# Final normalisation phase: pair-index loads merged two groups at a time, output stores moved from the scalar queue to the sync queue

A Trainium2 kernel in raw Bass, reviewed for correctness before it was run.

## The reference

~~~python
import numpy as np
import jax
import jax.numpy as jnp
def _softmax(x, axis=-1):
    return jax.nn.softmax(x, axis=axis)
def _gelu(x):
    return jax.nn.gelu(x, approximate=True)
def _silu(x):
    return jax.nn.silu(x)
def _sigmoid(x):
    return jax.nn.sigmoid(x)
def _layernorm(x, axis=-1, eps=1e-05):
    m = jnp.mean(x, axis=axis, keepdims=True)
    v = jnp.var(x, axis=axis, keepdims=True)
    return (x - m) / jnp.sqrt(v + eps)
def _scatter_add(tgt, idx, src, axis=0):
    return tgt.at[idx].add(src)
def _segment_sum(src, seg, n):
    return jax.ops.segment_sum(src, seg, n)
kernel_name = 'mk_gnn_resnorm_d1_gnn_r32_f652a3'
def setup_inputs(seed: int=0):
    np.random.seed(seed)
    _w = jnp.asarray
    def _rec_inputs():
        import jax
        import jax.numpy as jnp
        _gk = jax.random.key(seed)
        x = -0.0005121 + 1.001 * jax.random.normal(jax.random.fold_in(_gk, 1), (50000, 64), jnp.float32)
        src = jax.random.randint(jax.random.fold_in(_gk, 2), (50000,), 0, 50000, jnp.int32)
        dst = jnp.minimum((50000 * jax.random.uniform(jax.random.fold_in(_gk, 3), (50000,)) ** 2.0).astype(jnp.int32), 49999)
        _o = jnp.argsort(dst, stable=True)
        src = src[_o]
        dst = dst[_o]
        return (x, src, dst)
    x, src, dst = _rec_inputs()
    def _L0_gnn_setup():
        import jax, jax.numpy as jnp
        import numpy as np
        N = 50000
        E = 25000
        D = 64
        L = 3
        def _edge_conv(x, src, dst, w1, bb1, w2, bb2):
            xi = x[dst]
            xj = x[src]
            m = jnp.concatenate([xi, xj - xi], axis=-1)
            h = jax.nn.relu(m @ w1 + bb1) @ w2 + bb2
            agg = jax.ops.segment_sum(h, dst, num_segments=N)
            cnt = jax.ops.segment_sum(jnp.ones((dst.shape[0],), h.dtype), dst, num_segments=N)
            return agg / jnp.maximum(cnt, 1.0)[:, None]
        key = jax.random.key(seed)
        k_x, k_e, k_w1, k_w2 = jax.random.split(key, 4)
        s = 0.05
        x = jax.random.normal(k_x, (N, D), jnp.float32)
        edge_index = jax.random.randint(k_e, (2, E), 0, N)
        W1 = jax.random.normal(k_w1, (L, 2 * D, 4 * D), jnp.float32) * s
        b1 = jnp.zeros((L, 4 * D), jnp.float32)
        W2 = jax.random.normal(k_w2, (L, 4 * D, D), jnp.float32) * s
        b2 = jnp.zeros((L, D), jnp.float32)
        return {'x': x, 'edge_index': edge_index, 'W1': W1, 'b1': b1, 'W2': W2, 'b2': b2}
    _L0_gnn_all = _L0_gnn_setup()
    _L0_gnn_in = {k: v for k, v in _L0_gnn_all.items() if k in ('W1', 'b1', 'W2', 'b2')}
    del _L0_gnn_all
    return {'x': x, 'src': src, 'dst': dst, 'L0_gnn_W1': _L0_gnn_in['W1'], 'L0_gnn_b1': _L0_gnn_in['b1'], 'L0_gnn_W2': _L0_gnn_in['W2'], 'L0_gnn_b2': _L0_gnn_in['b2']}
def reference(x, src, dst, L0_gnn_W1, L0_gnn_b1, L0_gnn_W2, L0_gnn_b2):
    import jax
    import jax.numpy as jnp
    def _L0_gnn_ref(x, edge_index, W1, b1, W2, b2):
        import jax, jax.numpy as jnp
        import numpy as np
        N = 50000
        E = 25000
        D = 64
        L = 3
        def _edge_conv(x, src, dst, w1, bb1, w2, bb2):
            xi = x[dst]
            xj = x[src]
            m = jnp.concatenate([xi, xj - xi], axis=-1)
            h = jax.nn.relu(m @ w1 + bb1) @ w2 + bb2
            agg = jax.ops.segment_sum(h, dst, num_segments=N)
            cnt = jax.ops.segment_sum(jnp.ones((dst.shape[0],), h.dtype), dst, num_segments=N)
            return agg / jnp.maximum(cnt, 1.0)[:, None]
        src = edge_index[0]
        dst = edge_index[1]
        for l in range(L):
            x = _edge_conv(x, src, dst, W1[l], b1[l], W2[l], b2[l])
            if l < L - 1:
                x = jax.nn.relu(x)
        return x
    edge_index = jnp.stack([src, dst])
    x = _layernorm(x + _L0_gnn_ref(x, edge_index, L0_gnn_W1, L0_gnn_b1, L0_gnn_W2, L0_gnn_b2), axis=-1)
    return x
_drawn_inputs = setup_inputs
def setup_inputs(seed=0):
    import zlib
    import numpy as np
    out = dict(_drawn_inputs(seed))
    spreads = {'L0_gnn_b1': (0.0, 0.1), 'L0_gnn_b2': (0.0, 0.1)}
    factors = {'L0_gnn_W1': 2.722}
    for name, (base, spread) in spreads.items():
        noise = np.random.default_rng([zlib.crc32(name.encode()), seed]).standard_normal(out[name].shape)
        drawn = base * np.exp(spread * noise) if base else spread * noise
        out[name] = jnp.asarray(drawn.astype(out[name].dtype))
    for name, factor in factors.items():
        out[name] = (out[name] * factor).astype(out[name].dtype)
    return out
~~~

## The kernel before

This version passed the check below.

Parts that the change does not touch are left out, as marked.

~~~python
from contextlib import ExitStack
import concourse.bass as bass
from concourse import mybir
F32 = mybir.dt.float32
BF16 = mybir.dt.bfloat16
I32 = mybir.dt.int32
I16 = mybir.dt.int16
U8 = mybir.dt.uint8
ALU = mybir.AluOpType
ACT = mybir.ActivationFunctionType
AX = mybir.AxisListType
P = 128
N = 50000
E = 50000
D = 64
HID = 256
HH = HID // P
L = 3
T = 4
G = T * P
NG = -(-max(N, E) // G)
R = NG * G
ZERO_ROW = R
W = D + 2
PITCH = 2 * D + 2
COUNT = D
SLOTS = 4
EPS = 1e-5
XT_SLOTS = 7
XT_ROUNDS = NG // XT_SLOTS
CHUNK = R // XT_ROUNDS
OH = 8
OH_ROUNDS = NG * T // OH
def uses(k):
    return -(-(NG - k) // SLOTS)
def program(nc, x, src, dst, dst_next, dst_prev, dst_line, dst_line_back, w1, b1, w2, b2, out):
    ctx = ExitStack()
    with ctx:
        def sb(name, shape, dt=F32):
            return ctx.enter_context(nc.sbuf_tensor(name, shape, dt))
        def ps(name, shape):
            return ctx.enter_context(nc.psum_tensor(name, shape, F32))
        def sem(name):
            return ctx.enter_context(nc.semaphore(name))
        def sems(name, n):
            return [sem(f"{name}{k}") for k in range(n)]
        node_table = nc.dram_tensor("node_table", [R, W], F32).ap()
        xi_rows = nc.dram_tensor("xi_rows", [R, D], F32).ap()
        edge_rows = [nc.dram_tensor(f"edge_rows{l}", [R + 1, D if l < L - 1 else 2 * D], F32).ap() for l in range(L)]
        goes_on = nc.dram_tensor("goes_on", [2, R], U8).ap()
        def by_group(table):
            return table[0:R, :].rearrange("(g p t) d -> g p (t d)", p=P, t=T)
        ident = sb("ident", [P, P])
        before = sb("before", [P, NG])
        iota_lo = sb("iota_lo", [P, G], I16)
        iota_hi = sb("iota_hi", [P, NG])
        w1_sb = sb("w1_sb", [P, L, HID])
        w1b_low = sb("w1b_low", [D, L, HID])
        w2_sb = sb("w2_sb", [P, L, HH, D + 1])
        b1_sb = sb("b1_sb", [P, L * HH])
        b2_sb = sb("b2_sb", [D + 1, L])
        eps = sb("eps", [P, 1])
        src_i = sb("src_i", [P, NG * T], I32)
        dst_i = sb("dst_i", [P, NG * T], I32)
        dst_row = sb("dst_row", [P, NG * T], I32)
# ... lines 66 to 78 left out
        made_all = sb("made_all", [P, SLOTS * T * 2 * D])
        made = [made_all[:, k * T * 2 * D:(k + 1) * T * 2 * D] for k in range(SLOTS)]
        oh_lo = made_all[:, :].bitcast(BF16).rearrange("p (a t g) -> p a t g", a=2, t=OH // 2)
        zeros16 = sb("zeros16", [P, G], BF16)
# ... lines 83 to 90 left out
        before_scale = sb("before_scale", [P, NG * 2])
        pair_row = sb("pair_row", [P, NG * 2], I32)
        xt = [sb(f"xt{k}", [P, T, W]) for k in range(XT_SLOTS)]
        idx = [sb(f"idx{k}", [P, T], I32) for k in range(SLOTS)]
        rows = [sb(f"rows{k}", [P, T, PITCH]) for k in range(SLOTS)]
        flat = [r[:, :, :].rearrange("p t w -> p (t w)") for r in rows]
# ... lines 97 to 110 left out
        back_ps = ps("back_ps", [P, T, P])
        count_ps = hidden_ps[0][0:NG, 0, :]
        prefix_ps = hidden_ps[0][0:NG, 1, 0:1]
        facts_ps = [bank.rearrange("p (t h) -> p t h", t=T)[:, :, 0:NG] for bank in
                    (hidden_ps[1][:, 0, :], hidden_ps[1][:, 1, :], feat_ps[0][:, :], feat_ps[1][:, :])]
        dst_in = sem("dst_in")
        edges_in = sem("edges_in")
        weights_in = sem("weights_in")
        zero_row_in = sem("zero_row_in")
        constants = sem("constants")
        index_made = sem("index_made")
        parts_cut = sem("parts_cut")
        parts_made = sem("parts_made")
        weights_made = sem("weights_made")
        zeros_made = sem("zeros_made")
        onehot_made = sem("onehot_made")
        onehot_used = sem("onehot_used")
        counted = sem("counted")
        totals_made = sem("totals_made")
        prefixed = sem("prefixed")
        upto_step = sem("upto_step")
        facts_turned = sem("facts_turned")
        place_made = sem("place_made")
        facts_made = sem("facts_made")
        xt_loaded = sems("xt_loaded", XT_SLOTS)
        xt_filled = sem("xt_filled")
        xt_stored = sems("xt_stored", XT_SLOTS)
        line_in = sem("line_in")
        line_compared = sem("line_compared")
        line_stored = sem("line_stored")
        runs_in = sem("runs_in")
        run_end_made = sem("run_end_made")
        idx_loaded = sems("idx_loaded", SLOTS)
        pairs_loaded = sems("pairs_loaded", 2 * SLOTS)
        gathered = sems("gathered", SLOTS)
        near_loaded = sems("near_loaded", SLOTS)
        xi_stored = sems("xi_stored", SLOTS)
        turned = sem("turned")
        places_kept = sem("places_kept")
        feat_copied = sem("feat_copied")
        feat_filled = sem("feat_filled")
        hidden_made = sem("hidden_made")
        hidden_kept = sem("hidden_kept")
        value_made = sem("value_made")
        value_kept = sem("value_kept")
        summed = sem("summed")
        half_back = sem("half_back")
        back = sem("back")
        inv_step = sem("inv_step")
        rows_made = sem("rows_made")
        made_stored = sems("made_stored", SLOTS)
        behind_row_in = sem("behind_row_in")
        carried = sem("carried")
        behind_made = sem("behind_made")
        first_made = sem("first_made")
        pairs_added = sem("pairs_added")
        centred = sem("centred")
        cen_made = sem("cen_made")
        squared = sem("squared")
        root_made = sem("root_made")
        inv_made = sem("inv_made")
        passed = {e.engine: sem(name) for name, e in
                  (("passed_pool", nc.gpsimd), ("passed_sp", nc.sync), ("passed_dve", nc.vector), ("passed_pe", nc.tensor))}
        block = ctx.enter_context(nc.Block())
        def wait(eng, semaphore, value):
            if not isinstance(value, int) or value > 0:
                eng.wait_ge(semaphore, value)
        def exists(n):
            return not isinstance(n, int) or 0 <= n < NG
        def over_groups(eng, step, lag=0, first=1, size=SLOTS):
            for i in range(first):
                for k in range(size):
                    step(i, k)
            with eng.Fori(first, NG // size) as i:
                for k in range(size):
                    step(i, k)
            for n in range(NG // size * size, NG + lag):
                step(n // size, n % size)
        def wait_alone(eng, semaphore, value):
            wait(eng, semaphore, value)
            if not isinstance(value, int):
                eng.sem_inc(passed[eng.engine], 1)
        def slot_of(k, lag):
            return (k - lag) % SLOTS
        def slot_uses(i, k, lag):
            return i if k >= lag else i - 1
        assert SLOTS == 4
        def place_of(l, n):
            return NG - 1 - n if l == 1 else n
        def cols(n):
            return bass.ds(n * T, T)
        def edge_range(l, n):
            return (same_run_back if l == 1 else same_run)[:, bass.ds(n * G, G)]
        def along(l, ap):
            return ap[:, ::-1] if l == 1 else ap
        @block.sync
        def _(sp):
            sp.dma_start(dst_i[:, :], dst).then_inc(dst_in, 16)
            for a, ap in enumerate((dst_line, dst_line_back)):
                sp.dma_start(line[:, a, :], bass.AP(ap.tensor, 0, [[G, NG], [1, G + 1]])).then_inc(line_in, 16)
            sp.wait_ge(index_made, 1)
            sp.wait_ge(edges_in, 48)
            def first(i, k):
                n = i * SLOTS + k
                if exists(n):
                    wait(sp, xi_stored[k], 16 * i)
                    sp.dma_start(idx[k][:, :], dst_row[:, cols(n)]).then_inc(idx_loaded[k], 16)
                if exists(n - 2):
                    s = slot_of(k, 2)
                    sp.wait_ge(gathered[s], 16 * T * (slot_uses(i, k, 2) + 1))
                    if isinstance(n, int) and n - 2 + SLOTS >= NG:
                        sp.dma_start(idx[s][:, :], src_i[:, cols(s)]).then_inc(idx_loaded[s], 16)
                    sp.dma_start(by_group(xi_rows)[bass.ds(n - 2, 1), :, :].rearrange("a p (t d) -> p (a t) d", t=T),
                                 rows[s][:, :, 0:D]).then_inc(xi_stored[s], 16)
            over_groups(sp, first, lag=2)
            for l in range(L):
                near = by_group(xi_rows if l == 0 else edge_rows[l - 1])
                index = (src_i, end_of, start_of)[l]
                def load_index(i, k):
                    sp.dma_start(idx[k][:, :], index[:, cols(place_of(l, i * SLOTS + k))]).then_inc(idx_loaded[k], 16)
                def load_near(i, k):
                    sp.dma_start(rows[k][:, :, 0:D],
                                 near[bass.ds(place_of(l, i * SLOTS + k), 1), :, :].rearrange("a p (t d) -> p (a t) d", t=T))\
                        .then_inc(near_loaded[k], 16)
                if l == 0:
                    for k in range(SLOTS):
                        sp.wait_ge(xi_stored[k], 16 * uses(k))
                else:
                    if l == 1:
                        sp.wait_ge(places_kept, NG)
                    sp.wait_ge(turned, l * NG)
                    for k in range(SLOTS):
                        load_index(0, k)
                    for k in range(SLOTS):
                        sp.wait_ge(made_stored[k], 16 * uses(k) * l)
                for k in range(SLOTS):
                    load_near(0, k)
                if l == 1:
                    sp.dma_start(same_run[COUNT:COUNT + 1, G:R + G], same_run[COUNT + 1:COUNT + 2, G:R + G])\
                        .then_inc(behind_row_in, 16)
                def load(i, k):
                    if isinstance(i, int) and i == 0:
                        return
                    n = i * SLOTS + k
                    wait_alone(sp, turned, l * NG + n - SLOTS + 1)
                    if l == 0:
                        wait_alone(sp, places_kept, n - SLOTS + 1)
                    load_index(i, k)
                    load_near(i, k)
                over_groups(sp, load)
            def load_pair(i, k):
                n = i * 2 * SLOTS + k
                s, half = k % SLOTS, k // SLOTS
                wait(sp, pairs_added, 2 * (n - 2 * SLOTS + 1))
                if exists(n - SLOTS):
                    sp.dma_start(flat[s][:, T * D:2 * T * D], by_group(x)[bass.ds(n - SLOTS, 1), :, :].rearrange("a p n -> p (a n)"))\
                        .then_inc(near_loaded[s], 16)
                if exists(n):
                    sp.dma_start(idx[s][:, 2 * half:2 * half + 2], pair_row[:, bass.ds(n * 2, 2)]).then_inc(pairs_loaded[k], 16)
            sp.wait_ge(facts_made, 3)
            sp.wait_ge(turned, L * NG)
            over_groups(sp, load_pair, lag=SLOTS, size=2 * SLOTS)
            for k in range(SLOTS):
                sp.wait_ge(made_stored[k], 16 * uses(k) * (L + 1))
        @block.gpsimd
        def _(pool):
            pool.memset(w2_sb[:, :, :, :], 0.0)
            pool.memset(ident[:, :], 0.0)
            pool.memset(before[:, :], 1.0)
            pool.memset(eps[:, :], EPS)
            pool.memset(zeros16[:, :], 0.0)
            pool.iota(iota_lo[:, :], [[1, G]], base=0, channel_multiplier=0, allow_small_or_imprecise_dtypes=True)
            pool.iota(iota_hi[:, :], [[1, NG]], base=0, channel_multiplier=0, allow_small_or_imprecise_dtypes=True)
            pool.drain().then_inc(constants, 1)
            pool.affine_select(out=ident[:, :], in_=ident[:, :], compare_op=ALU.not_equal, fill=1.0,
                               base=0, pattern=[[-1, P]], channel_multiplier=1).then_inc(constants, 1)
            pool.affine_select(out=before[:, :], in_=before[:, :], compare_op=ALU.is_gt, fill=0.0,
                               base=0, pattern=[[1, NG]], channel_multiplier=-1).then_inc(constants, 1)
            def gather(table, turn, ready, places):
                last_row = pool.to_reg(table.shape[0] - 1)
                def step(i, k):
                    if isinstance(i, int) and i == 0:
                        ready(k)
                    wait_alone(pool, idx_loaded[k], 16 * (turn * uses(k) + i + 1))
                    for t in range(T):
                        pool.indirect_dma_start(
                            out=places(k, t), out_offset=None, in_=table,
                            in_offset=bass.IndirectOffsetOnAxis(ap=idx[k][:, t:t + 1], axis=0),
                            bounds_check=last_row).then_inc(gathered[k], 16)
                over_groups(pool, step)
            def gather_pairs(table):
                last_row = pool.to_reg(table.shape[0] - 1)
                def step(i, k):
                    n = i * 2 * SLOTS + k
                    s, half = k % SLOTS, k // SLOTS
                    if isinstance(n, int) and n == 0:
                        edges_ready(L - 1)(0)
                    wait_alone(pool, pairs_loaded[k], 16 * (i + 1))
                    if not isinstance(n, int) or n >= SLOTS:
                        wait_alone(pool, pairs_added, 2 * (n - SLOTS + 1))
                    for a in range(T // 2):
                        pool.indirect_dma_start(
                            out=flat[s][:, a * 2 * D:(a + 1) * 2 * D], out_offset=None, in_=table,
                            in_offset=bass.IndirectOffsetOnAxis(ap=idx[s][:, 2 * half + a:2 * half + a + 1], axis=0),
                            bounds_check=last_row).then_inc(gathered[s], 16)
                over_groups(pool, step, size=2 * SLOTS)
            def nothing(k):
                pass
            def nodes_ready(k):
                if k == 0:
                    for j in range(XT_SLOTS):
                        pool.wait_ge(xt_stored[j], 16 * XT_ROUNDS)
            def edges_ready(l):
                def ready(k):
                    if k == 0:
                        pool.wait_ge(zero_row_in, 16 * L)
                        for j in range(SLOTS):
                            pool.wait_ge(made_stored[j], 16 * uses(j) * (l + 1))
                return ready
            def near_half(k, t):
                return rows[k][:, t, 0:D]
            def far_half(k, t):
                return rows[k][:, t, D:2 * D]
            def far_half_and_places(k, t):
                return rows[k][:, t, D:D + W]
            gather(x, 0, nothing, near_half)
            gather(node_table, 1, nodes_ready, far_half_and_places)
            gather(edge_rows[0], 2, edges_ready(0), far_half)
            gather(edge_rows[1], 3, edges_ready(1), far_half)
            gather_pairs(edge_rows[2])
        @block.tensor
        def _(pe):
            pe.wait_ge(constants, 1)
            pe.matmul(count_ps, zeros16[:, 0:NG], zeros16[:, :], start=True, stop=False)
            with pe.Fori(0, OH_ROUNDS) as i:
                for h in range(2):
                    pe.wait_ge(onehot_made, i * 2 + h + 1)
# ... lines 348 to 361 left out
            for l in range(L):
                at = l * NG
                def stages(i, k):
                    n = i * SLOTS + k
                    if exists(n):
                        pe.wait_ge(gathered[k], 16 * T * ((l + 1) * uses(k) + i + 1))
                        pe.wait_ge(near_loaded[k], 16 * (l * uses(k) + i + 1))
                        wait(pe, feat_copied, at + n - 1)
                        if l:
# ... lines 371 to 374 left out
                    def first_half_back():
                        if l == L - 1 and exists(n - 4):
                            wait(pe, rows_made, at + n - 4)
                            wait_alone(pe, summed, at + n - 3)
                            for t in range(T):
                                last = pe.transpose(back_ps[:, t, 0:D], sums[k % 2][0:D, 1 + t:G + 1:T], ident[0:D, 0:D])
                            last.then_inc(half_back, 1)
                    draining = isinstance(n, int) and n > NG - 1
                    if not draining:
                        first_half_back()
                    if exists(n - 1):
                        b = (k - 1) % 2
                        pe.wait_ge(feat_copied, at + n)
# ... lines 388 to 393 left out
                    def sums_back():
                        if l < L - 1 and exists(n - 3):
                            wait(pe, rows_made, at + n - 3)
                            pe.wait_ge(summed, at + n - 2)
                            for t in range(T):
                                last = pe.transpose(back_ps[:, t, 0:D + 1], sums[(k - 3) % 2][0:D + 1, 1 + t:G + 1:T],
                                                    ident[0:D + 1, 0:D + 1])
                            last.then_inc(back, 1)
                        if l == L - 1 and exists(n - 4):
                            wait_alone(pe, half_back, n - 3)
                            wait_alone(pe, summed, at + n - 2)
# ... lines 405 to 407 left out
                    def second_product():
                        if exists(n - 2):
                            b = k % 2
                            width = D + 1 if l < L - 1 else D
# ... lines 412 to 421 left out
                    else:
                        sums_back()
                        second_product()
                over_groups(pe, stages, lag=3 if l < L - 1 else 4)
        @block.scalar
        def _(act):
# ... lines 428 to 440 left out
            def table(i):
                for k in range(XT_SLOTS):
                    wait(act, xt_stored[k], 16 * i)
                    act.dma_start(xt[k][:, :, 0:D],
                                  by_group(x)[bass.ds(i * XT_SLOTS + k, 1), :, :].rearrange("a p (t d) -> p (a t) d", t=T))\
                        .then_inc(xt_loaded[k], 16)
                if isinstance(i, int) and i == 0:
                    act.wait_ge(line_compared, 2)
                    for a in range(2):
                        act.dma_start(goes_on[a, :].rearrange("(h c) -> h c", c=G), line_on[:, a, :]).then_inc(line_stored, 16)
                    act.wait_ge(line_stored, 32)
                act.dma_start(same_run[0:D + 1, bass.ds(i * CHUNK, CHUNK)],
                              goes_on[0:1, bass.ds(i * CHUNK, CHUNK)].broadcast_to([D + 1, CHUNK])).then_inc(runs_in, 16)
                act.dma_start(same_run[D + 1:P, bass.ds(i * CHUNK + G, CHUNK)],
                              goes_on[0:1, bass.ds(i * CHUNK, CHUNK)].broadcast_to([P - D - 1, CHUNK])).then_inc(runs_in, 16)
                act.dma_start(same_run_back[:, bass.ds(i * CHUNK, CHUNK)],
                              goes_on[1:2, bass.ds(i * CHUNK, CHUNK)].broadcast_to([D + 1, CHUNK])).then_inc(runs_in, 16)
                if isinstance(i, int) and i == 0:
                    act.wait_ge(place_made, 2)
                for k in range(XT_SLOTS):
                    act.wait_ge(xt_loaded[k], 16 * (i + 1))
                    act.activation(xt[k][:, :, D:W].bitcast(I32).rearrange("p t a -> p a t"),
                                   place_t[:, :, bass.ds(i * XT_SLOTS + k, 1), :].rearrange("p a b t -> p a (b t)"),
                                   ACT.Copy).then_inc(xt_filled, 1)
                    act.wait_ge(xt_filled, i * XT_SLOTS + k + 1)
                    act.dma_start(node_table.rearrange("(g p t) d -> g p (t d)", p=P, t=T)[bass.ds(i * XT_SLOTS + k, 1), :, :]
                                  .rearrange("a p n -> p (a n)"),
                                  xt[k][:, :, :].rearrange("p t d -> p (t d)")).then_inc(xt_stored[k], 16)
# ... lines 469 to 471 left out
            for l in range(L):
                at = l * NG
                def stages(i, k):
                    n = i * SLOTS + k
                    if exists(n):
                        wait(act, hidden_made, 2 * (at + n - 1))
                        act.wait_ge(turned, at + n + 1)
                        p0 = D if l else 0
                        act.activation(feat[k % 2][p0:P, :], feat_ps[k % 2][p0:P, :], ACT.Copy)\
                            .then_inc(feat_copied, 1)
                    if exists(n - 1):
                        b = (k - 1) % 2
                        wait(act, value_made, at + n - 2)
# ... lines 485 to 488 left out
                    def keep_value():
                        if exists(n - 2):
                            b = k % 2
                            width = D + 1 if l < L - 1 else D
                            wait(act, summed, at + n - 3)
                            act.wait_ge(value_made, at + n - 1)
                            act.activation(value[b][0:width, :], value_ps[0:width, :], ACT.Identity,
                                           bias=b2_sb[0:width, l:l + 1]).then_inc(value_kept, 1)
                    draining = isinstance(n, int) and n > NG - 1
                    if draining:
                        keep_value()
                    if l == L - 1 and exists(n - 4):
                        wait(act, made_stored[k], 16 * (l * uses(k) + slot_uses(i, k, 4)))
                        act.wait_ge(back, at + n - 3)
                        act.activation(made[k][:, :], back_ps[:, :, :].rearrange("p t d -> p (t d)"), ACT.Copy)\
                            .then_inc(rows_made, 1)
                    if not draining:
                        keep_value()
                    lag = 3 if l < L - 1 else 4
                    if exists(n - lag):
                        s, width = slot_of(k, lag), edge_rows[l].shape[1]
                        act.wait_ge(rows_made, at + n - lag + 1)
                        act.dma_start(by_group(edge_rows[l])[bass.ds(place_of(l, n - lag), 1), :, :].rearrange("a p n -> p (a n)"),
                                      made[s][:, 0:T * width]).then_inc(made_stored[s], 16)
                over_groups(act, stages, lag=3 if l < L - 1 else 4)
            def norm(i, k):
                n = i * SLOTS + k
                if exists(n):
                    wait(act, inv_made, n - 3)
                    act.wait_ge(centred, n + 1)
                    for t in range(T):
                        wait(act, squared, T * n + t)
                        act.activation(sq[:, :], res[k][:, t, :], ACT.Square, bias=neg_mean[k][:, t:t + 1],
                                       accum_out=var[k][:, 0, t:t + 1]).then_inc(squared, 1)
                    act.wait_ge(squared, T * (n + 1))
                    act.activation(var[k][:, 1, :], var[k][:, 0, :], ACT.Sqrt, bias=eps[:, :], scale=1.0 / D)\
                        .then_inc(root_made, 1)
                if exists(n - 3):
                    s = slot_of(k, 3)
                    act.wait_ge(rows_made, L * NG + n - 2)
                    act.dma_start(by_group(out)[bass.ds(n - 3, 1), :, :].rearrange("a p n -> p (a n)"),
                                  made[s][:, 0:T * D]).then_inc(made_stored[s], 16)
            over_groups(act, norm, lag=3)
        @block.vector
        def _(dve):
            dve.memset(b2_sb[D:D + 1, :], 1.0).then_inc(weights_made, 1)
            dve.wait_ge(dst_in, 16)
            dve.tensor_scalar(dst_row[:, :], dst_i[:, :], N - 1, None, ALU.min).then_inc(index_made, 1)
            dve.tensor_scalar(hi_i[:, :], dst_i[:, :], 9, None, ALU.logical_shift_right).then_inc(parts_cut, 1)
            dve.tensor_scalar(lo_i[:, :], dst_i[:, :], G - 1, None, ALU.bitwise_and).then_inc(parts_cut, 1)
            dve.wait_ge(parts_cut, 2)
            dve.tensor_copy(hi[:, :], hi_i[:, :]).then_inc(parts_made, 1)
            dve.tensor_copy(lo[:, :], lo_i[:, :]).then_inc(parts_made, 1)
            dve.wait_ge(line_in, 32)
            for a in range(2):
                dve.tensor_tensor(line_on[:, a, :], line[:, a, 1:G + 1], line[:, a, 0:G], ALU.is_equal).then_inc(line_compared, 1)
            dve.wait_ge(edges_in, 48)
            for a in range(2):
                dve.tensor_tensor(run_end[:, a, :], dst_i[:, :], dst_nb[:, a, :], ALU.not_equal).then_inc(run_end_made, 1)
            dve.wait_ge(constants, 1)
            dve.wait_ge(parts_made, 2)
            q = OH // 2
            def onehot(i):
                for h in range(2):
                    wait(dve, onehot_used, i * 2 + h - 1)
                    dve.tensor_tensor(oh_hi[:, h, :, :], iota_hi[:, :].unsqueeze(1).broadcast_to([P, q, NG]),
                                      hi[:, bass.ds(i * OH + h * q, q)].unsqueeze(2).broadcast_to([P, q, NG]),
                                      ALU.is_equal)
                    for t in range(q):
                        last = dve.tensor_scalar(oh_lo[:, h, t, :], iota_lo[:, :], lo[:, bass.ds(i * OH + h * q + t, 1)],
                                                 None, ALU.is_ge)
                    last.then_inc(onehot_made, 1)
            onehot(0)
            with dve.Fori(1, OH_ROUNDS) as i:
                onehot(i)
            dve.wait_ge(counted, 1)
# ... lines 565 to 571 left out
            dve.wait_ge(upto_step, 3)
            for a, (first, off) in enumerate(((1, -1.0), (0, 0.0))):
                dve.scalar_tensor_tensor(facts[:, a, :], upto[:, first:first + G], off - ZERO_ROW, has[:, :],
                                         ALU.add, ALU.mult).then_inc(upto_step, 1)
            for a in range(2):
# ... lines 577 to 595 left out
            dve.tensor_copy(before_scale.rearrange("p (h t) -> p t h", t=2), facts_ps[3][:, 1:T:2, :])
            dve.tensor_scalar(pair_row.rearrange("p (h t) -> p t h", t=2), facts_ps[3][:, 0:T:2, :], float(ZERO_ROW), None,
                              ALU.add).then_inc(facts_made, 1)
            dve.wait_ge(weights_in, 16 * (2 + L + 2))
# ... lines 600 to 602 left out
            for l in range(L):
                at = l * NG
                def stages(i, k):
                    n = i * SLOTS + k
                    if exists(n) and l == 0:
                        dve.wait_ge(gathered[k], 16 * T * (uses(k) + i + 1))
                        dve.tensor_copy(end_of[:, cols(n)], rows[k][:, :, 2 * D].bitcast(I32))
                        dve.tensor_copy(start_of[:, cols(n)], rows[k][:, :, 2 * D + 1].bitcast(I32)).then_inc(places_kept, 1)
                    if exists(n) and l:
                        wait(dve, hidden_made, 2 * (at + n - 1))
                        dve.wait_ge(turned, at + n + 1)
                        wait(dve, feat_filled, at - NG + n)
                        carry = 0.0 if isinstance(n, int) and n == 0 else along(l, feat[(k - 1) % 2][0:D, :])[:, G - 1:G]
                        dve.tensor_tensor_scan(along(l, feat[k % 2][0:D, :]), edge_range(l, n)[0:D, :],
                                               along(l, feat_ps[k % 2][0:D, :]), carry, ALU.mult, ALU.add)\
                            .then_inc(feat_filled, 1)
                    if l < L - 1 and exists(n - 3):
                        b, s = (k - 3) % 2, slot_of(k, 3)
                        m = n - 3
                        g = place_of(l, m)
# ... lines 623 to 627 left out
                        dve.wait_ge(inv_step, 2 * (at + m) + 2)
                        wait(dve, made_stored[s], 16 * (l * uses(s) + slot_uses(i, k, 3)))
                        dve.scalar_tensor_tensor(made[s][:, 0:T * D].rearrange("p (t d) -> p t d", t=T), back_ps[:, :, 0:D], 0.0,
                                                 inv[b][:, 1, :].unsqueeze(2).broadcast_to([P, T, D]), ALU.max, ALU.mult)\
                            .then_inc(rows_made, 1)
                    m = n - 2
                    b = k % 2
                    start = isinstance(m, int) and m == 0
                    if l < L - 1 and exists(m):
                        wait(dve, back, at + m - 1)
                        dve.wait_ge(value_kept, at + m + 1)
                        wait(dve, summed, at + m)
                        carry = 0.0 if start else along(l, sums[1 - b][0:D + 1, 1:G + 1])[:, G - 1:G]
                        dve.tensor_tensor_scan(along(l, sums[b][0:D + 1, 1:G + 1]), edge_range(l, m)[0:D + 1, :],
                                               along(l, value[b][0:D + 1, :]), carry, ALU.mult, ALU.add).then_inc(summed, 1)
                    if l == L - 1 and (exists(m) or (isinstance(m, int) and m == NG)):
                        last = isinstance(m, int) and m == NG
                        p0, p1 = (D if last else 0), (D if start else P)
                        dve.wait_ge(back, at + m - 1)
# ... lines 647 to 649 left out
                        if not start:
                            dve.wait_ge(behind_made, m)
                        dve.tensor_tensor_scan(sums[b][p0:p1, 1:G + 1], same_run[p0:p1, bass.ds(m * G, G)], value[b][p0:p1, :],
                                               0.0 if start else sums[1 - b][p0:p1, G:G + 1], ALU.mult, ALU.add)\
                            .then_inc(summed, 1)
# ... lines 655 to 659 left out
                        if not last:
                            dve.wait_ge(summed, at + m + 1)
                            dve.wait_ge(carried, m + 2)
                            dve.scalar_tensor_tensor(value[1 - b][D:P, :], same_run[0:D, bass.ds(m * G, G)], 0.0,
                                                     sums[b][0:D, 0:G], ALU.is_equal, ALU.mult).then_inc(behind_made, 1)
                if l == L - 1:
                    dve.wait_ge(behind_row_in, 16)
                over_groups(dve, stages, lag=3, first=2 if l == 0 else 1)
            def norm(i, k):
                n = i * SLOTS + k
                if exists(n):
                    dve.wait_ge(gathered[k], 16 * T * (L + 1) * uses(k) + 16 * (T // 2) * (i + 1))
                    dve.wait_ge(near_loaded[k], 16 * (L * uses(k) + i + 1))
                    xs = [flat[k][:, (T + t) * D:(T + t + 1) * D] for t in range(T)]
                    own = [flat[k][:, (t // 2) * 2 * D:(t // 2) * 2 * D + D] for t in range(T)]
                    ahead = [flat[k][:, (t // 2) * 2 * D + D:(t // 2 + 1) * 2 * D] for t in range(T)]
                    def own_part(t):
                        dve.scalar_tensor_tensor(res[k][:, t, :], own[t], own_scale[:, bass.ds(n * T + t, 1)], xs[t],
                                                 ALU.mult, ALU.add, accum_out=total_of[k][:, t:t + 1] if t % 2 else None)\
                            .then_inc(first_made, 1)
                    own_part(0)
                if exists(n - 1):
                    s = slot_of(k, 1)
                    dve.wait_ge(centred, n)
                    dve.tensor_tensor(cen[s][:, :, :], res[s][:, :, :],
# ... lines 685 to 698 left out
                if exists(n - 2):
                    dve.wait_ge(inv_made, n - 1)
                    dve.wait_ge(cen_made, n - 1)
                    dve.wait_ge(made_stored[s], 16 * (L * uses(s) + slot_uses(i, k, 2)))
                    dve.tensor_tensor(made[s][:, 0:T * D].rearrange("p (t d) -> p t d", t=T), cen[s][:, :, :],
                                      var[s][:, 2, :].unsqueeze(2).broadcast_to([P, T, D]), ALU.mult).then_inc(rows_made, 1)
                if exists(n):
                    dve.wait_ge(pairs_added, 2 * n + 2)
# ... lines 707 to 710 left out
def kernel(x, src, dst, L0_gnn_W1, L0_gnn_b1, L0_gnn_W2, L0_gnn_b2):
# ... lines 712 to 736 left out
    args = [nc.dram_tensor(name, a.shape, mybir.dt.from_np(a.dtype), kind="ExternalInput").ap()
            for name, a in arrays.items()]
    out = nc.dram_tensor("out_dram", (R, D), F32, kind="ExternalOutput").ap()
# ... lines 740 to 743 left out
~~~

## The change

In the final residual and layernorm phase, the sync engine takes over the output stores, so that the scalar engine only runs the Square and Sqrt activations. One DMA now brings the pair indices of two groups into one `idx` slot, which halves the index loads and lets `idx_loaded` replace the eight `pairs_loaded` semaphores. The stores run `STORE_LAG = 2 * SLOTS + 3` groups behind the step number, so that the sync queue should seldom wait for `rows_made` ahead of a load.

~~~diff
--- before.py
+++ after.py
@@ -28,8 +28,9 @@
 EPS = 1e-5
 XT_SLOTS = 7
 XT_ROUNDS = NG // XT_SLOTS
 CHUNK = R // XT_ROUNDS
+STORE_LAG = 2 * SLOTS + 3
 OH = 8
 OH_ROUNDS = NG * T // OH
 def uses(k):
     return -(-(NG - k) // SLOTS)
@@ -140,9 +141,8 @@
         line_stored = sem("line_stored")
         runs_in = sem("runs_in")
         run_end_made = sem("run_end_made")
         idx_loaded = sems("idx_loaded", SLOTS)
-        pairs_loaded = sems("pairs_loaded", 2 * SLOTS)
         gathered = sems("gathered", SLOTS)
         near_loaded = sems("near_loaded", SLOTS)
         xi_stored = sems("xi_stored", SLOTS)
         turned = sem("turned")
@@ -257,20 +257,26 @@
                         wait_alone(sp, places_kept, n - SLOTS + 1)
                     load_index(i, k)
                     load_near(i, k)
                 over_groups(sp, load)
-            def load_pair(i, k):
+            def load_and_store(i, k):
                 n = i * 2 * SLOTS + k
-                s, half = k % SLOTS, k // SLOTS
                 wait(sp, pairs_added, 2 * (n - 2 * SLOTS + 1))
                 if exists(n - SLOTS):
+                    s = k % SLOTS
                     sp.dma_start(flat[s][:, T * D:2 * T * D], by_group(x)[bass.ds(n - SLOTS, 1), :, :].rearrange("a p n -> p (a n)"))\
                         .then_inc(near_loaded[s], 16)
-                if exists(n):
-                    sp.dma_start(idx[s][:, 2 * half:2 * half + 2], pair_row[:, bass.ds(n * 2, 2)]).then_inc(pairs_loaded[k], 16)
+                if k % 2 == 0 and exists(n - 2):
+                    s = (k - 2) % (2 * SLOTS) // 2
+                    sp.dma_start(idx[s][:, :], pair_row[:, bass.ds((n - 2) * 2, T)]).then_inc(idx_loaded[s], 16)
+                if exists(n - STORE_LAG):
+                    s = (k - STORE_LAG) % SLOTS
+                    sp.wait_ge(rows_made, L * NG + n - STORE_LAG + 1)
+                    sp.dma_start(by_group(out)[bass.ds(n - STORE_LAG, 1), :, :].rearrange("a p n -> p (a n)"),
+                                 made[s][:, 0:T * D]).then_inc(made_stored[s], 16)
             sp.wait_ge(facts_made, 3)
             sp.wait_ge(turned, L * NG)
-            over_groups(sp, load_pair, lag=SLOTS, size=2 * SLOTS)
+            over_groups(sp, load_and_store, lag=STORE_LAG, first=2, size=2 * SLOTS)
             for k in range(SLOTS):
                 sp.wait_ge(made_stored[k], 16 * uses(k) * (L + 1))
         @block.gpsimd
         def _(pool):
@@ -301,18 +307,19 @@
             def gather_pairs(table):
                 last_row = pool.to_reg(table.shape[0] - 1)
                 def step(i, k):
                     n = i * 2 * SLOTS + k
-                    s, half = k % SLOTS, k // SLOTS
+                    s, at = k % SLOTS, k % 2 * 2
                     if isinstance(n, int) and n == 0:
                         edges_ready(L - 1)(0)
-                    wait_alone(pool, pairs_loaded[k], 16 * (i + 1))
+                    if k % 2 == 0:
+                        wait_alone(pool, idx_loaded[k // 2], 16 * ((L + 1) * uses(k // 2) + i + 1))
                     if not isinstance(n, int) or n >= SLOTS:
                         wait_alone(pool, pairs_added, 2 * (n - SLOTS + 1))
                     for a in range(T // 2):
                         pool.indirect_dma_start(
                             out=flat[s][:, a * 2 * D:(a + 1) * 2 * D], out_offset=None, in_=table,
-                            in_offset=bass.IndirectOffsetOnAxis(ap=idx[s][:, 2 * half + a:2 * half + a + 1], axis=0),
+                            in_offset=bass.IndirectOffsetOnAxis(ap=idx[k // 2][:, at + a:at + a + 1], axis=0),
                             bounds_check=last_row).then_inc(gathered[s], 16)
                 over_groups(pool, step, size=2 * SLOTS)
             def nothing(k):
                 pass
@@ -522,14 +529,9 @@
                                        accum_out=var[k][:, 0, t:t + 1]).then_inc(squared, 1)
                     act.wait_ge(squared, T * (n + 1))
                     act.activation(var[k][:, 1, :], var[k][:, 0, :], ACT.Sqrt, bias=eps[:, :], scale=1.0 / D)\
                         .then_inc(root_made, 1)
-                if exists(n - 3):
-                    s = slot_of(k, 3)
-                    act.wait_ge(rows_made, L * NG + n - 2)
-                    act.dma_start(by_group(out)[bass.ds(n - 3, 1), :, :].rearrange("a p n -> p (a n)"),
-                                  made[s][:, 0:T * D]).then_inc(made_stored[s], 16)
-            over_groups(act, norm, lag=3)
+            over_groups(act, norm)
         @block.vector
         def _(dve):
             dve.memset(b2_sb[D:D + 1, :], 1.0).then_inc(weights_made, 1)
             dve.wait_ge(dst_in, 16)
~~~

## The check

The check is the build for the chip, then a run in the instruction-level simulator with its race detector on. The run must end, and the outputs must be finite and agree with the reference within bounds. The ways it can end:

A. it passes
B. a data race: two accesses to the same memory (SBUF, PSUM or DRAM) that nothing orders, a PSUM bank conflict among them
C. a semaphore race: a wait that different increments can meet, or an increment or clear that is not ordered with a wait and can change what the wait sees
D. deadlock or hang: instructions wait on each other for ever, whether the build finds the cycle, the simulator stops, or the run times out
E. NaN or inf turns up in an output or on the way
F. wrong values: finite, but they differ from the reference by more than the check allows
G. a read of memory that was never written or still holds another tile's data, or an access out of bounds
H. the build refuses the kernel: no space, an operand or instruction that the hardware rules do not allow, or a check of the builder such as low-precision accumulation
I. the chip stops the program with an error

## The review, before the run

Numbers: `NG` = 98, `SLOTS` = 4, `L` = 3, `STORE_LAG` = 11, and `uses` = 25, 25, 24, 24.

**Index slots (safe).** Groups 2j and 2j+1 share `idx[j % 4]`. The sync engine loads this at step g+2 (g = 2j), after `pairs_added` has reached 2(g-5), so groups up to g-6 are finished. The previous users of the slot are g-8 and g-7. The first overwrite is covered by `sp.wait_ge(turned, L * NG)`. The columns `ds((n - 2) * 2, T)` end at 196, the width of `pair_row`.

**`idx_loaded` counts (safe).** Four earlier gather passes leave 16·4·`uses(s)`. The pool waits for 16·((L+1)·uses + i + 1). At n = 96 it needs 13 pair loads on slot 0, and j = 0, 4, …, 48 gives 13. Odd groups need no new wait, because the pool has already waited for the same load. No two loads of one slot are in flight together.

**x loads and gathers (safe).** At step n, x for group n-4 goes into slot `k % SLOTS` after group n-8 has finished. The pool still waits for group n-4 before gathering group n into the near half.

**`made` and `made_stored` (ordered).** Each store waits for its own `rows_made` value. The vector engine waits for group m-4's store before it writes group m. That store is sync step m+7, which needs only pairs up to group m-1. The vector engine passed those before trip m+2, where it makes group m, so the steady state has no cycle.

**Loop split (safe).** `first=2` starts the dynamic loop at n = 16, past the lag of 11. Negative groups are excluded in the static steps. The scalar loop without a lag still covers all 98 groups, and no remaining scalar step needs a drain.

**Drain of the sync loop (least trusted).** The tail of `over_groups` runs `range(NG // size * size, NG + lag)`, now n = 96 to 108. Every step first executes, without an `exists` guard,

`wait(sp, pairs_added, 2 * (n - 2 * SLOTS + 1))`

The helper `wait` skips values that are not positive but applies no upper cap. With the old lag of 4 the last step was n = 101, with threshold 188. Now:

- n = 105: threshold 196
- n = 106: threshold 198
- n = 107: threshold 200
- n = 108: threshold 202

`pairs_added` gains two per existing group: the vector engine waits for `2 * n + 2` inside `if exists(n)`, and the pool and sync formulas use the same rate. The incrementing lines are left out, but increments in drain trips would need groups that do not exist. The final value is therefore 2·98 = 196.

The sync engine stops at n = 106, before storing group 95, and groups 96 and 97 are never stored either. The other engines can finish: the vector engine's last `made` write, group 97, needs only group 93's store, which is issued at n = 104. No later instruction raises `pairs_added`, so the run cannot end. The wait needed a cap at `2 * NG`, or a guard restricting it to steps that still load something.

**Numerics and shapes.** The arithmetic is unchanged, and so are the output store's source and destination slices.

Chances: A 4%, B 2%, C 1%, D 91%, E 0%, F 1%, G 0%, H 1%, I 0%.

Forecast: D

## The result

The version deadlocked.

~~~text
DeadlockException: Deadlock detected!
simulate(): machine quiescent with 5 timeline(s) still parked — deadlock:
  core 0 I-4583: parked on SemWait { wait: SyncWait { sync_type: semaphore, id: 97, ant_name: Some("barrier_Pool_Activation_PE_DVE_SP_release"), wait_mode: sem_ge_imm, wait_value: Some(1), wait_reg: None }, receive_overhead_ns: 4 }
  core 0 I-4585: parked on SemWait { wait: SyncWait { sync_type: semaphore, id: 97, ant_name: Some("barrier_Pool_Activation_PE_DVE_SP_release"), wait_mode: sem_ge_imm, wait_value: Some(1), wait_reg: None }, receive_overhead_ns: 12 }
  core 0 I-4587: parked on SemWait { wait: SyncWait { sync_type: semaphore, id: 97, ant_name: Some("barrier_Pool_Activation_PE_DVE_SP_release"), wait_mode: sem_ge_imm, wait_value: Some(1), wait_reg: None }, receive_overhead_ns: 11 }
  core 0 I-4591: parked on SemWait { wait: SyncWait { sync_type: semaphore, id: 96, ant_name: Some("barrier_Pool_Activation_PE_DVE_SP_gather"), wait_mode: sem_ge_imm, wait_value: Some(4), wait_reg: None }, receive_overhead_ns: 8 }
  core 0 I-746: parked on SemWait { wait: SyncWait { sync_type: semaphore, id: 176, ant_name: Some("pairs_added"), wait_mode: sem_ge_imm, wait_value: Some(198), wait_reg: None }, receive_overhead_ns: 0 }
  The program has branches, so an instruction said to be still to come may never run.
  Core 0: SP is stuck at I-746 (EventSemaphore, just before kernel.py:274): pairs_added (Sem176) is 196 and must be >= 198. Everything found on this core that adds to it has run; DVE I-4555 (TensorScalarPtr, kernel.py:698) is the last in program order.
  Core 0: PE is stuck at I-4585 (EventSemaphore, just after kernel.py:413): barrier_Pool_Activation_PE_DVE_SP_release (Sem97) is 0 and must be >= 1. PL I-4592 (EventSemaphore) would add 4, but comes 1 instruction after I-4591, where PL is stuck.
  Core 0: DVE is stuck at I-4587 (EventSemaphore, just after kernel.py:705): barrier_Pool_Activation_PE_DVE_SP_release (Sem97) is 0 and must be >= 1. PL I-4592 (EventSemaphore) would add 4, but comes 1 instruction after I-4591, where PL is stuck.
  Core 0: ACT is stuck at I-4583 (EventSemaphore, just after kernel.py:531): barrier_Pool_Activation_PE_DVE_SP_release (Sem97) is 0 and must be >= 1. PL I-4592 (EventSemaphore) would add 4, but comes 1 instruction after I-4591, where PL is stuck.
  Core 0: PL is stuck at I-4591 (EventSemaphore, just after kernel.py:319): barrier_Pool_Activation_PE_DVE_SP_gather (Sem96) is 3 and must be >= 4. SP I-4588 (Drain) would add 1, but comes 9 instructions after I-746, where SP is stuck.
~~~

## The repair

A later version passed the same check. Against the failing version:

~~~diff
--- before.py
+++ after.py
@@ -254,19 +254,20 @@
                     n = i * SLOTS + k
                     wait_alone(sp, turned, l * NG + n - SLOTS + 1)
                     if l == 0:
                         wait_alone(sp, places_kept, n - SLOTS + 1)
                     load_index(i, k)
                     load_near(i, k)
                 over_groups(sp, load)
             def load_and_store(i, k):
                 n = i * 2 * SLOTS + k
-                wait(sp, pairs_added, 2 * (n - 2 * SLOTS + 1))
+                if exists(n - 2 * SLOTS):
+                    sp.wait_ge(pairs_added, 2 * (n - 2 * SLOTS + 1))
                 if exists(n - SLOTS):
                     s = k % SLOTS
                     sp.dma_start(flat[s][:, T * D:2 * T * D], by_group(x)[bass.ds(n - SLOTS, 1), :, :].rearrange("a p n -> p (a n)"))\
                         .then_inc(near_loaded[s], 16)
                 if k % 2 == 0 and exists(n - 2):
                     s = (k - 2) % (2 * SLOTS) // 2
                     sp.dma_start(idx[s][:, :], pair_row[:, bass.ds((n - 2) * 2, T)]).then_inc(idx_loaded[s], 16)
                 if exists(n - STORE_LAG):
                     s = (k - STORE_LAG) % SLOTS
~~~

## Why

**The fault.** The sync engine's final loop runs `over_groups(sp, load_and_store, lag=STORE_LAG, first=2, size=2 * SLOTS)`, and every step begins with `wait(sp, pairs_added, 2 * (n - 2 * SLOTS + 1))`. The change lengthened the drain of this loop from `lag=SLOTS` to `STORE_LAG = 2 * SLOTS + 3`, which is 11. The wait line stayed as it was.

`over_groups` ends with `for n in range(NG // size * size, NG + lag):`. With `NG` = 98 and `size` = 8 it covered n = 96 to 101 before the change, and the largest threshold was 2 · (101 − 7) = 188. It now covers n = 96 to 108. The thresholds at n = 105, 106, 107 and 108 are 196, 198, 200 and 202.

The helper `wait` drops values that are not positive, but has no upper bound. `pairs_added` rises by two per group, so its final value is 196. The tool reports that number: "pairs_added (Sem176) is 196 and must be >= 198". The value 198 belongs to n = 106, where the sync engine should store group 106 − 11 = 95.

The largest threshold is 2 · (`NG` + lag − 8), so any lag up to 8 would have stayed within 196. A lag of 11 does not.

**Who waits for whom.** The waiter is the sync engine at I-746, in its drain steps. Nobody holds what it needs. The last adder in program order is DVE I-4555, which has run, and the tool says that everything found on the core that adds to the semaphore has run. This is a count that is never reached, not a cycle.

The four other parked engines follow from it. The gather barrier stands at 3 of 4. Its missing part is the sync engine's Drain I-4588, which comes 9 instructions after I-746 in that engine's code. Pool is stuck at I-4591, waiting for that part. Pool's I-4592, one instruction later, would release the scalar, vector and tensor engines.

**The repair.** It puts `if exists(n - 2 * SLOTS):` before the wait. For integer n, `exists` is true only from 0 to `NG` − 1, so the last guarded step is n = 105, with the reachable threshold 196. In the `Fori` part n is not an integer, `exists` returns true, and the wait is emitted as before.

For n up to 7 the guard is false, and there `wait` had dropped the value anyway. The move from `wait` to `sp.wait_ge` therefore changes nothing else.

This is a cure. The wait protects the refill of the `flat` and `idx` slots. At n = 106 to 108 both `exists(n - SLOTS)` and `exists(n - 2)` are false, so nothing is refilled. The only work left is the store, and `sp.wait_ge(rows_made, L * NG + n - STORE_LAG + 1)` orders that. At n = 108 it asks for 392, that is 294 plus 98 groups.

The rest of the failing change stays in the version that passes and had no part in the fault: the shared `idx` slots, the `idx_loaded` counts, `first=2`, and the removal of the stores from the scalar engine.

**Not settled.** The lines that increment `pairs_added` are left out; the final value rests on the tool's message. No run shows whether moving the stores saves time. Capping the threshold at `2 * NG` should also end the hang (not run).

## On a chip

By the code the harm would be the same on a chip: the sync engine would wait for ever for a value that no instruction brings about, and the output rows of groups 95 to 97 would not be stored. The Trainium skill's page "Debugging Trainium Hangs" names unsatisfiable semaphore waits among the causes of kernel hangs; this version was not run on a chip.

## The review in hindsight

The review was right in letter, line and step. What decided it was to work out the static tail's range with the new lag and put its last trips into the unguarded wait: "n = 106: threshold 198", set against a final value of "2·98 = 196". The tool's message shows both numbers.

The increments are in lines left out. The review took the rate from the wait on `2 * n + 2` under `if exists(n)` and from the agreement of the pool's and sync engine's formulas, and it said so; the run confirmed the value.

It also closed the rival suspicion of a cycle in the steady state before it turned to the drain, and predicted that the other engines could finish. The dump agrees: they are parked at the barrier after their own code. Its suggested guard has the same form as the repair, with a slightly different condition.

## What to carry to other kernels

When a pipelined loop gets a longer lag, work out the last drain trip and put it into every wait of the body, including waits that the change did not touch. Compare each threshold with the final value of its semaphore: a helper that drops values that are not positive guards the start of the loop and not its end. In a drain, a wait for the work of group n − k needs a test that group n − k exists, or a threshold that stays within the final value of its semaphore.
